# A change to a kernel

A Trainium2 kernel in Tile for eight cores. Each change is traced through the code before it is run; then its result is given, and at the end why.

## The reference

~~~python
import numpy as np
import jax
import jax.numpy as jnp
def _softmax(x, axis=-1):
    return jax.nn.softmax(x, axis=axis)
def _gelu(x):
    return jax.nn.gelu(x, approximate=True)
def _silu(x):
    return jax.nn.silu(x)
def _sigmoid(x):
    return jax.nn.sigmoid(x)
def _layernorm(x, axis=-1, eps=1e-05):
    m = jnp.mean(x, axis=axis, keepdims=True)
    v = jnp.var(x, axis=axis, keepdims=True)
    return (x - m) / jnp.sqrt(v + eps)
def _scatter_add(tgt, idx, src, axis=0):
    return tgt.at[idx].add(src)
def _segment_sum(src, seg, n):
    return jax.ops.segment_sum(src, seg, n)
kernel_name = 'mk_macaron_d1_jaxref_r8_598669'
def setup_float32(seed: int=0):
    np.random.seed(seed)
    _w = jnp.asarray
    def _L0_attn_setup():
        import jax, jax.numpy as jnp
        import numpy as np
        B_SZ, L, H, P = (4, 512, 128, 128)
        R_MIN, R_MAX, MAX_PHASE = (0.0, 1.0, 6.28)
        key = jax.random.key(0)
        ks = jax.random.split(key, 8)
        inputs = jax.random.normal(ks[0], (B_SZ, L, H), dtype=jnp.float32)
        u1 = jax.random.uniform(ks[1], (P,))
        nu = -0.5 * jnp.log(u1 * (R_MAX ** 2 - R_MIN ** 2) + R_MIN ** 2)
        nu_log = jnp.log(nu)
        u2 = jax.random.uniform(ks[2], (P,))
        theta_log = jnp.log(MAX_PHASE * u2)
        B_re = jax.random.normal(ks[3], (P, H)) * jnp.sqrt(0.5 / P)
        B_im = jax.random.normal(ks[4], (P, H)) * jnp.sqrt(0.5 / P)
        C_re = jax.random.normal(ks[5], (H, P)) * jnp.sqrt(1.0 / H)
        C_im = jax.random.normal(ks[6], (H, P)) * jnp.sqrt(1.0 / H)
        D = jax.random.normal(ks[7], (H,))
        diag_lambda = jnp.exp(-jnp.exp(nu_log) + 1j * jnp.exp(theta_log))
        gamma_log = jnp.log(jnp.sqrt(1.0 - jnp.abs(diag_lambda) ** 2))
        return {'inputs': inputs, 'nu_log': nu_log.astype(jnp.float32), 'theta_log': theta_log.astype(jnp.float32), 'B_re': B_re.astype(jnp.float32), 'B_im': B_im.astype(jnp.float32), 'C_re': C_re.astype(jnp.float32), 'C_im': C_im.astype(jnp.float32), 'D': D.astype(jnp.float32), 'gamma_log': gamma_log.astype(jnp.float32)}
    _L0_attn_in = _L0_attn_setup()
    def _L0_ffn_setup():
        import jax, jax.numpy as jnp
        import numpy as np
        DIM = 128
        HIDDEN = 512
        N_EXPERTS = 8
        K = 2
        TEMP = 1.0
        def _expert_ffn(xf, wa, ba, wb, bb):
            h = xf @ wa.T + ba
            h1, h2 = jnp.split(h, 2, axis=-1)
            h = jax.nn.silu(h1) * h2
            return h @ wb.T + bb
        key = jax.random.key(0)
        ks = jax.random.split(key, 7)
        s = 0.02
        x = jax.random.normal(ks[0], (4, 256, DIM), dtype=jnp.float32)
        router_w = jax.random.normal(ks[1], (N_EXPERTS, DIM), dtype=jnp.float32) * s
        router_b = jnp.zeros((N_EXPERTS,), dtype=jnp.float32)
        w1 = jax.random.normal(ks[2], (N_EXPERTS, 2 * HIDDEN, DIM), dtype=jnp.float32) * s
        b1 = jnp.zeros((N_EXPERTS, 2 * HIDDEN), dtype=jnp.float32)
        w2 = jax.random.normal(ks[3], (N_EXPERTS, DIM, HIDDEN), dtype=jnp.float32) * s
        b2 = jnp.zeros((N_EXPERTS, DIM), dtype=jnp.float32)
        return {'x': x, 'router_w': router_w, 'router_b': router_b, 'w1': w1, 'b1': b1, 'w2': w2, 'b2': b2}
    _L0_ffn_in = _L0_ffn_setup()
    _d = {'L0_attn_inputs': _L0_attn_in['inputs'], 'L0_attn_nu_log': _L0_attn_in['nu_log'], 'L0_attn_theta_log': _L0_attn_in['theta_log'], 'L0_attn_B_re': _L0_attn_in['B_re'], 'L0_attn_B_im': _L0_attn_in['B_im'], 'L0_attn_C_re': _L0_attn_in['C_re'], 'L0_attn_C_im': _L0_attn_in['C_im'], 'L0_attn_D': _L0_attn_in['D'], 'L0_attn_gamma_log': _L0_attn_in['gamma_log'], 'L0_ffn_router_w': _L0_ffn_in['router_w'], 'L0_ffn_router_b': _L0_ffn_in['router_b'], 'L0_ffn_w1': _L0_ffn_in['w1'], 'L0_ffn_b1': _L0_ffn_in['b1'], 'L0_ffn_w2': _L0_ffn_in['w2'], 'L0_ffn_b2': _L0_ffn_in['b2']}
    _x0 = _d['L0_attn_inputs']
    _d['L0_attn_inputs'] = jax.random.normal(jax.random.fold_in(jax.random.key(0), 1), (4, 1024, 128), dtype=_x0.dtype)
    del _x0
    return _d
def reference_float32(L0_attn_inputs, L0_attn_nu_log, L0_attn_theta_log, L0_attn_B_re, L0_attn_B_im, L0_attn_C_re, L0_attn_C_im, L0_attn_D, L0_attn_gamma_log, L0_ffn_router_w, L0_ffn_router_b, L0_ffn_w1, L0_ffn_b1, L0_ffn_w2, L0_ffn_b2):
    def _L0_attn_ref(inputs, nu_log, theta_log, B_re, B_im, C_re, C_im, D, gamma_log):
        import jax, jax.numpy as jnp
        import numpy as np
        B_SZ, L, H, P = (4, 512, 128, 128)
        R_MIN, R_MAX, MAX_PHASE = (0.0, 1.0, 6.28)
        batch_size, input_length, _ = inputs.shape
        Lambda = jnp.exp(-jnp.exp(nu_log) + 1j * jnp.exp(theta_log))
        Bmat = B_re + 1j * B_im
        Cmat = C_re + 1j * C_im
        gamma = jnp.exp(gamma_log)
        B_norm = Bmat * gamma[:, None]
        def apply_step(elem_i, elem_j):
            a_i, bu_i = elem_i
            a_j, bu_j = elem_j
            return (a_j * a_i, a_j * bu_i + bu_j)
        Ls = jnp.broadcast_to(Lambda, (batch_size, input_length, Lambda.shape[0]))
        Bu = jnp.einsum('ph,blh->blp', B_norm, inputs.astype(B_norm.dtype))
        _, xs = jax.lax.associative_scan(apply_step, (Ls, Bu), axis=1)
        Cx = jnp.einsum('hp,blp->blh', Cmat, xs).real
        Du = D * inputs
        return Cx + Du
    def _L0_ffn_ref(x, router_w, router_b, w1, b1, w2, b2):
        import jax, jax.numpy as jnp
        import numpy as np
        DIM = 128
        HIDDEN = 512
        N_EXPERTS = 8
        K = 2
        TEMP = 1.0
        def _expert_ffn(xf, wa, ba, wb, bb):
            h = xf @ wa.T + ba
            h1, h2 = jnp.split(h, 2, axis=-1)
            h = jax.nn.silu(h1) * h2
            return h @ wb.T + bb
        b, t, d = x.shape
        logits = (x @ router_w.T + router_b) / TEMP
        topk_val, topk_idx = jax.lax.top_k(logits, K)
        weights = jax.nn.softmax(topk_val, axis=-1)
        xf = x.reshape(-1, d)
        outs = jax.vmap(_expert_ffn, in_axes=(None, 0, 0, 0, 0))(xf, w1, b1, w2, b2)
        outs = jnp.transpose(outs, (1, 0, 2))
        idx = topk_idx.reshape(-1, K)
        gathered = jnp.take_along_axis(outs, idx[:, :, None], axis=1)
        combined = (gathered * weights.reshape(-1, K, 1)).sum(axis=1)
        return combined.reshape(b, t, d)
    x = L0_attn_inputs
    x = x + 0.5 * _L0_ffn_ref(_layernorm(x, axis=-1), L0_ffn_router_w, L0_ffn_router_b, L0_ffn_w1, L0_ffn_b1, L0_ffn_w2, L0_ffn_b2)
    x = x + _L0_attn_ref(_layernorm(x, axis=-1), L0_attn_nu_log, L0_attn_theta_log, L0_attn_B_re, L0_attn_B_im, L0_attn_C_re, L0_attn_C_im, L0_attn_D, L0_attn_gamma_log)
    x = x + 0.5 * _L0_ffn_ref(_layernorm(x, axis=-1), L0_ffn_router_w, L0_ffn_router_b, L0_ffn_w1, L0_ffn_b1, L0_ffn_w2, L0_ffn_b2)
    return x
_drawn_inputs = setup_float32
def setup_float32(seed=0):
    import zlib
    import numpy as np
    out = dict(_drawn_inputs(seed))
    spreads = {'L0_ffn_router_b': (0.0, 0.355), 'L0_ffn_b1': (0.0, 0.8), 'L0_ffn_b2': (0.0, 0.1)}
    factors = {'L0_ffn_w1': 8.0, 'L0_ffn_w2': 8.0}
    for name, (base, spread) in spreads.items():
        noise = np.random.default_rng([zlib.crc32(name.encode()), seed]).standard_normal(out[name].shape)
        drawn = base * np.exp(spread * noise) if base else spread * noise
        out[name] = jnp.asarray(drawn.astype(out[name].dtype))
    for name, factor in factors.items():
        out[name] = (out[name] * factor).astype(out[name].dtype)
    return out
def setup_inputs():
    return {k: jnp.asarray(v).astype(jnp.bfloat16) for k, v in setup_float32(0).items()}
def reference(**inputs):
    out = reference_float32(**{k: v.astype(jnp.float32) for k, v in inputs.items()})
    return jax.tree.map(lambda v: v.astype(jnp.bfloat16), out)
~~~

## The kernel

This version passes the check below.

~~~python
import contextlib
import math
import concourse.bass as bass
from concourse import mybir
F32 = mybir.dt.float32
F16 = mybir.dt.float16
BF16 = mybir.dt.bfloat16
ACT = mybir.ActivationFunctionType
OP = mybir.AluOpType
AX = mybir.AxisListType
ET = mybir.EngineType
P = 128
Q = P - 1
E = 8
NB = 4
GROUPS = [list(range(8))]
MAGIC = 12582912.0
TRANSPOSES = ((1, (0,)), (1, (1,)), (2, (0, 1)), (1, (2, 3)), (2, (2, 3)), (1, (4, 5)), (1, (6, 7)), (2, (4, 5, 6, 7)))
POOL_TINY = 142
WARM = 10
URGENT = {-40: 0, -39: 0.5, -38: 1, -37: 0.5, -80: 1}
BOUNCE = ("r3",)
AHEAD = {"DVE": 0, "ACT": 300, "POOL": 200, "PE": 50}
XD = ("r0", "r1", "R0", "R1", "R3")
NORM_V = ("r0", "l1", "R0", "R1", "R2")
OFF1, OFF2 = (0, 2, 4, 6), (1, 3, 5)
YLEAD, P2OFF, RPR, STEP1, STEP2 = 2, 1.1, -8, 8, 6
SLOTS = {"p1": 2, "p2": 2, "y": 1, "m": 3, "sl": 5, "hh": 8, "p2s": 2}
def bc(ap, d, n):
    ap = ap.unsqueeze(d)
    shape = list(ap.shape)
    shape[d] = n
    return ap.broadcast_to(shape)
def input_shard_spec():
    return {"L0_attn_inputs": (None, ("core_a", "core_b", "hbm"), None)}
class Plan:
    CROSS = 200
    LAT = {
        ("ACT", "DVE"): 152, ("ACT", "POOL"): 180, ("ACT", "PE"): 200, ("ACT", "ACT"): 135,
        ("DVE", "ACT"): 200, ("DVE", "POOL"): 155, ("DVE", "PE"): 195, ("DVE", "DVE"): 127,
        ("POOL", "ACT"): 110, ("POOL", "DVE"): 110, ("POOL", "PE"): 110, ("POOL", "POOL"): 106,
        ("PE", "PE"): 0,
    }
    FILL = 105
    def __init__(self):
        self.tasks, self.writers, self.at = [], {}, {}
        self.alloc, self.users, self.free = {}, {}, {}
    def add(self, opts, r=(), w=(), pr=0, ps=None):
        k = len(self.tasks)
        self.tasks.append((opts, tuple(r), tuple(w), pr, ps))
        for key in w:
            self.writers.setdefault(key, []).append(k)
        for key in set(r) | set(w):
            self.users.setdefault(key, []).append(k)
    def place(self):
        n = len(self.tasks)
        deps = []
        for k, (opts, r, w, pr, ps) in enumerate(self.tasks):
            d = set()
            for key in r:
                ws = self.writers.get(key, [])
                assert ws or key in self.at, key
                d.update(ws)
            for key in w:
                d.update(j for j in self.writers[key] if j < k)
            deps.append(d - {k})
        start, done, eng_of = {}, {}, {}
        free = dict(self.free)
        holders = {tag: [None] * c for tag, c in SLOTS.items()}
        todo = set(range(n))
        users_left = {}
        order = []
        def slot_time(tag):
            best = None
            for h in holders[tag]:
                if h is None:
                    return 0
                us = self.users[h]
                if all(u in done for u in us):
                    t = max(done[u] for u in us) + self.CROSS
                    best = t if best is None else min(best, t)
            return best
        while any(self.tasks[k][3] < 900 for k in todo):
            best = None
            for k in todo:
                opts, r, w, pr, ps = self.tasks[k]
                if pr >= 900 and free.get("PE", 0) > 9000:
                    continue
                if any(j not in done for j in deps[k]):
                    continue
                st = 0
                if ps is not None:
                    st = slot_time(ps[1])
                    if st is None:
                        continue
                base = max([st] + [self.at[key] for key in r if key in self.at])
                for o, (eng, cost, fn) in enumerate(opts):
                    t = base
                    for j in deps[k]:
                        t = max(t, done[j] + self.LAT.get((eng_of[j], eng), self.CROSS))
                    t = max(t, free.get(eng, 0))
                    c = (t - AHEAD.get(eng, 0) * URGENT.get(pr, 0), pr, o, k, t)
                    if best is None or c < best:
                        best = c
            assert best is not None, [self.tasks[k][1:4] for k in sorted(todo)][:5]
            _, pr, o, k, t = best
            opts, r, w, _, ps = self.tasks[k]
            eng, cost, fn = opts[o]
            if callable(cost):
                cost = cost(t)
            if eng == "PE" and t > free.get("PE", 0) + 10:
                cost += self.FILL
            if ps is not None:
                key, tag = ps[0], ps[1]
                hs = holders[tag]
                pick = None
                for i, h in enumerate(hs):
                    tt = 0 if h is None else (max(done[u] for u in self.users[h]) if all(u in done for u in self.users[h]) else None)
                    if tt is not None and (pick is None or tt < pick[0]):
                        pick = (tt, i)
                hs[pick[1]] = key
            start[k], done[k], eng_of[k] = t, t + cost, eng
            free[eng] = t + cost
            todo.discard(k)
            order.append((t, len(order), k, o))
        self.order = sorted(order)
        return max(done.values())
def kernel(tc, ins, outs):
    nc = tc.nc
    out = outs[0]
    x_in = ins["L0_attn_inputs"]
    v, s, g, pe, sp = nc.vector, nc.scalar, nc.gpsimd, nc.tensor, nc.sync
    with contextlib.ExitStack() as st_:
        en = st_.enter_context
        const = en(tc.sbuf_pool(name="const", bufs=1))
        pools = {
            "sl": en(tc.sbuf_pool(name="psl", bufs=SLOTS["sl"])),
            "p2s": en(tc.sbuf_pool(name="pp2s", bufs=SLOTS["p2s"])),
            "hh": en(tc.sbuf_pool(name="phh", bufs=SLOTS["hh"])),
        }
        for tag in ("p1", "p2", "y", "m"):
            pools[tag] = en(tc.psum_pool(name="ps_" + tag, bufs=SLOTS[tag]))
        en(tc.manual_schedule(engines={ET.Pool, ET.SP, ET.PE, ET.Activation, ET.DVE}))
        pl_ = Plan()
        tl = {}
        def sb(key, shape, dt):
            tl[key] = const.tile(shape, dt, name=key.replace(".", "_"))
            return tl[key]
        def pe_cost(cols, n=1):
            return lambda t: cols / (1.2 if t < 7000 else 1.95) + n
        def act_cost(n, ptr=False, sbuf=False):
            return (93 if sbuf else 50) + n / 1.2 + (94 if ptr else 0)
        def dve(n, rate=0.96, extra=0):
            return 65 + n / rate + extra
        def add(eng, cost, fn, r=(), w=(), pr=0, ps=None):
            pl_.add([(eng, cost, fn)], r, w, pr, ps)
        s.preload_act_table(ACT.Exp)
        xb = sb("xb", [P, NB, P], BF16)
        xs = x_in[:, :, :].rearrange("b p d -> p b d")
        sp.dma_start(out=xb[:, 0:1], in_=xs[:, 0:1])
        rwn = sb("rwn", [E, P], BF16)
        vec = sb("vec", [P, 4], BF16)
        for i, k in enumerate(("nu_log", "theta_log", "gamma_log")):
            s.dma_start(out=vec[:, i : i + 1], in_=ins["L0_attn_" + k][:].unsqueeze(1))
        s.dma_start(out=rwn[:], in_=ins["L0_ffn_router_w"][:, :])
        rb = sb("rb", [E, 1], BF16)
        b2n = sb("b2n", [E, P], BF16)
        lrn = sb("lrn", [P, 4, P], BF16)
        pl_.at["x0"], pl_.at["rwn"], pl_.at["vec"] = 2200, 3800, 3400
        for i in range(1, NB):
            pl_.at[f"x{i}"] = 4500
        w1T, w2T = {}, {}
        when = 4500
        for k, es in TRANSPOSES:
            n = len(es)
            if k == 1:
                t = sb(f"w1T{es[0]}", [P, 1, n * 1024], BF16)
                sp.dma_start_transpose(out=t[:], in_=ins["L0_ffn_w1"][es[0] : es[0] + n].rearrange("e h d -> (e h) d"))
            else:
                t = sb(f"w2T{es[0]}", [P, 4, n * P], BF16)
                sp.dma_start_transpose(out=t[:], in_=ins["L0_ffn_w2"][es[0] : es[0] + n].rearrange("e d h -> (e d) h"))
            for i, e in enumerate(es):
                if k == 1:
                    w1T[e] = t[:, 0, i * 1024 : (i + 1) * 1024]
                else:
                    w2T[e] = t[:, :, i * P : (i + 1) * P]
                pl_.at[f"w{k}T{e}"] = when
            size = n * (2 if k == 1 else 1)
            if k == 1 and es[0] == 0:
                sp.dma_start(out=xb[:, 1:4], in_=xs[:, 1:4])
                when += 100
            when += 1180 if size <= 2 else 2004
        pl_.at["loaded"] = when + 500
        pl_.free["SP"] = when - 1500
        w1f = sb("w1f", [P, E, 1024], F16)
        ident = sb("ident", [P, P], F32)
        cmat = sb("cmat", [P, P], BF16)
        x1t = sb("x1t", [P, 2, NB, P], F16)
        NI = P + 8
        io = sb("io", [P, NI], F32)
        nhalf = sb("nhalf", [P, 2], F32)
        identb = sb("identb", [P, P], BF16)
        ident16 = sb("ident16", [P, P], F16)
        sel = sb("sel", [E, E, P], F16)
        rwf = sb("rwf", [E, P], F32)
        rwT = sb("rwT", [P, E], F32)
        def pool_dma(key, fn, pr):
            add("POOL", 531, fn, w=[key + "'"], pr=pr)
            add("DMA" + key, 2000, lambda: None, r=[key + "'"], w=[key], pr=pr)
        add("POOL", 135, lambda: g.memset(ident[:], 1.0), w=["id0"], pr=-100)
        add("POOL", 238, lambda: g.affine_select(out=ident[:], in_=ident[:], pattern=[[-1, P]], compare_op=OP.is_equal, fill=0.0, base=0, channel_multiplier=1), r=["id0"], w=["ident"], pr=-99)
        pool_dma("rb", lambda: g.dma_start(out=rb[:], in_=ins["L0_ffn_router_b"][:].unsqueeze(1)), -97)
        pool_dma("b1row", lambda: g.dma_start(out=w1f[Q:P], in_=ins["L0_ffn_b1"][:, :].unsqueeze(0)), -96)
        add("POOL", 238, lambda: g.affine_select(out=cmat[:], in_=ident[:], pattern=[[0, P]], compare_op=OP.not_equal, fill=-1.0, base=-Q, channel_multiplier=1), r=["ident"], w=["cmat"], pr=-98.5)
        def iotas():
            g.iota(io[:, :P], pattern=[[1, P]], base=0, channel_multiplier=0, allow_small_or_imprecise_dtypes=True)
            g.iota(io[:, P:], pattern=[[-128, 8]], base=128 * 7, channel_multiplier=0, allow_small_or_imprecise_dtypes=True)
        add("POOL", 260, iotas, w=["io"], pr=-94)
        pool_dma("b2n", lambda: g.dma_start(out=b2n[:], in_=ins["L0_ffn_b2"][:, :]), -93)
        add("POOL", 455, lambda: g.memset(x1t[:, 1], 1.0), w=["x1s1"], pr=-70)
        pool_dma("D", lambda: g.dma_start(out=vec[:, 3:4], in_=ins["L0_attn_D"][:].unsqueeze(1)), -72)
        for i, k in enumerate(("B_re", "B_im", "C_re", "C_im")):
            pool_dma("lrn" + str(i), lambda i=i, k=k: g.dma_start(out=lrn[:, i], in_=ins["L0_attn_" + k][:, :]), -71)
        add("DVE", 70, lambda: v.memset(nhalf[:], -0.5), w=["nhalf"], pr=-100)
        epst = sb("epst", [P, 1], F32)
        add("DVE", 70, lambda: v.memset(epst[:], 1e-5), w=["epst"], pr=-100)
        x32s = sb("x32s", [P, 3, P], F32)
        add("DVE", 470, lambda: v.memset(x32s[:], 1.0), w=["x32s"], pr=-98)
        add("DVE", 541, lambda: v.memset(x1t[:, 0], 1.0), w=["x1s0"], pr=-99)
        add("DVE", 135, lambda: v.tensor_copy(out=identb[:], in_=ident[:]), r=["ident"], w=["identb"], pr=-60)
        add("DVE", 135, lambda: v.tensor_copy(out=ident16[:], in_=ident[:]), r=["ident"], w=["ident16"], pr=-85)
        add("ACT", 947, lambda: s.activation(out=sel[:], in_=ident[:E, :E].unsqueeze(2).broadcast_to([E, E, P]), func=ACT.Copy), r=["ident"], w=["sel"], pr=-99)
        add("DVE", 135, lambda: v.tensor_scalar(out=rwf[:], in0=rwn[:], scalar1=0.5, scalar2=None, op0=OP.mult), r=["rwn"], w=["rwf0"], pr=-90)
        add("DVE", 135, lambda: v.tensor_scalar(out=rwf[:, :Q], in0=rwf[:, :Q], scalar1=rwf[:, Q:], scalar2=None, op0=OP.subtract), r=["rwf0"], w=["rwf1"], pr=-90)
        add("DVE", 70, lambda: v.tensor_scalar(out=rwf[:, Q:], in0=rb[:], scalar1=0.5, scalar2=None, op0=OP.mult), r=["rb", "rwf1"], w=["rwf"], pr=-90)
        def new(key, tag, shape, dt):
            tl[key] = pools[tag].tile(shape, dt, name=tag, tag=tag)
            return tl[key]
        def prw():
            pe.transpose(new("prw", "m", [P, E], F32)[:], rwf[:], ident[:E, :E])
        add("PE", 60, prw, r=["rwf", "ident"], w=["prw"], pr=-90, ps=("prw", "m"))
        add("DVE", 73, lambda: v.tensor_copy(out=rwT[:], in_=tl["prw"][:]), r=["prw"], w=["rwT"], pr=-90)
        warm = sb("warm", [P, 512], BF16)
        add("DVE", 141, lambda: v.memset(warm[:], 0.0), w=["warm"], pr=-101)
        def warm_up():
            t = new("wps", "m", [P, 512], F32)
            for _ in range(9):
                pe.matmul(t[:], lhsT=warm[:, :P], rhs=warm[:], start=True, stop=True)
        add("PE", 9 * 428, warm_up, r=["warm"], w=["wps"], pr=-200, ps=("wps", "m"))
        for i in range(WARM):
            key = f"wps{i}"
            add("PE", pe_cost(512), lambda key=key: pe.matmul(new(key, "m", [P, 512], F32)[:], lhsT=warm[:, :P], rhs=warm[:], start=True, stop=True), r=["warm", "wps"], w=[key], pr=900 + i, ps=(key, "m"))
        ex = sb("ex", [P, 3], F32)
        nnu = sb("nnu", [P, 2], F32)
        th = sb("th", [P, 1], F32)
        r0 = sb("r0", [P, 2, P], F32)
        r1 = sb("r1", [P, P], F32)
        wm = sb("wm", [P, 7], F32)
        ang = sb("ang", [P, 2, NI], F32)
        rnd = sb("rnd", [P, 2, NI], F32)
        trig = sb("trig", [P, 2, NI], F32)
        trg = sb("trg", [P, 2, P], F16)
        tr16 = sb("tr16", [P, 2, P], F16)
        wtab = sb("wtab", [P, 2, 16], F32)
        wc = sb("wc", [P, 2, E], F32)
        lrT = sb("lrT", [P, 6, P], BF16)
        dD = sb("dD", [P, P], F16)
        df = sb("df", [P, 1], F32)
        TP = -92
        add("ACT", 96, lambda: s.activation(out=ex[:], in_=vec[:, 0:3], func=ACT.Exp), r=["vec"], w=["ex"], pr=TP)
        def nnus():
            v.tensor_scalar(out=nnu[:, 0:1], in0=ex[:, 0:1], scalar1=-1.0, scalar2=None, op0=OP.mult)
            v.tensor_scalar(out=nnu[:, 1:2], in0=ex[:, 0:1], scalar1=128.0, scalar2=None, op0=OP.mult)
            v.tensor_scalar(out=th[:], in0=ex[:, 1:2], scalar1=1.0 / (2 * math.pi), scalar2=None, op0=OP.mult)
        add("DVE", 210, nnus, r=["ex"], w=["nnu"], pr=TP)
        def exps():
            s.activation(out=r1[:], in_=io[:, :P], func=ACT.Exp, bias=nnu[:, 0:1], scale=nnu[:, 0:1])
            s.activation(out=wm[:], in_=io[:, P : P + 7], func=ACT.Exp, bias=nnu[:, 1:2], scale=nnu[:, 0:1])
            s.preload_act_table_set("silu_and_others")
        add("ACT", 387 + 286 + 1283, exps, r=["nnu", "io"], w=["exps"], pr=TP)
        LP = -50
        add("POOL", 594, lambda: g.tensor_scalar(out=ang[:, 0], in0=io[:], scalar1=th[:], scalar2=None, op0=OP.mult), r=["nnu", "io"], w=["ang0"], pr=LP)
        add("POOL", 512, lambda: g.tensor_scalar(out=ang[:, 1], in0=ang[:, 0], scalar1=0.25, scalar2=None, op0=OP.add), r=["ang0"], w=["ang1"], pr=LP)
        add("POOL", 1079, lambda: g.tensor_scalar(out=rnd[:], in0=ang[:], scalar1=MAGIC, scalar2=MAGIC, op0=OP.add, op1=OP.subtract), r=["ang1"], w=["rnd"], pr=LP)
        add("POOL", 712, lambda: g.tensor_tensor(out=ang[:], in0=ang[:], in1=rnd[:], op=OP.subtract), r=["rnd"], w=["ang2"], pr=LP)
        add("ACT", 320, lambda: s.activation(out=trig[:], in_=ang[:], func=ACT.Sin, scale=6.283184), r=["ang2", "exps"], w=["trig"], pr=LP)
        add("POOL", 241, lambda: g.memset(r0[:], 0.0), w=["r0z"], pr=LP)
        add("POOL", 335, lambda: g.tensor_copy(out=r0[:, :, 1:], in_=r1[:, 0:1].unsqueeze(1).broadcast_to([P, 2, P - 1])), r=["r0z", "exps"], w=["r0"], pr=LP)
        add("POOL", 894, lambda: g.tensor_scalar(out=trg[:], in0=trig[:, :, :P], scalar1=ex[:, 2:3], scalar2=None, op0=OP.mult), r=["trig"], w=["trg"], pr=LP)
        add("POOL", 336, lambda: g.tensor_copy(out=tr16[:], in_=trig[:, :, :P]), r=["trig"], w=["tr16"], pr=LP)
        add("POOL", 55, lambda: g.memset(wtab[:], 0.0), w=["wtz"], pr=LP)
        add("POOL", 171, lambda: g.tensor_tensor(out=wtab[:, :, :7], in0=trig[:, :, P : P + 7], in1=bc(wm[:], 1, 2), op=OP.mult), r=["trig", "wtz"], w=["wtab"], pr=LP)
        add("POOL", 124, lambda: g.tensor_copy(out=df[:], in_=vec[:, 3:4]), r=["D"], w=["df"], pr=LP)
        add("POOL", 574, lambda: g.tensor_scalar(out=dD[:], in0=ident[:], scalar1=df[:], scalar2=None, op0=OP.mult), r=["df", "ident"], w=["dD"], pr=LP)
        pid = v.partition_id()
        add("DVE", 77, lambda: v.tensor_copy(out=wc[:], in_=wtab[:, :, bass.ds(7 - pid, E)]), r=["wtab"], w=["wc"], pr=LP)
        def plr():
            t = new("plr", "m", [P, 4, P], BF16)
            for i in range(4):
                pe.transpose(t[:, i], lrn[:, i], identb[:])
        add("PE", pe_cost(512, 4), plr, r=["lrn0", "lrn1", "lrn2", "lrn3", "identb"], w=["plr"], pr=LP, ps=("plr", "m"))
        add("ACT", 478, lambda: s.activation(out=lrT[:, 0:4], in_=tl["plr"][:], func=ACT.Copy), r=["plr"], w=["lrT"], pr=LP)
        add("POOL", 812, lambda: g.tensor_scalar(out=lrT[:, 4:6], in0=lrT[:, 2:4], scalar1=-1.0, scalar2=None, op0=OP.mult), r=["lrT"], w=["lrN"], pr=LP)
        def prep(e):
            for h in range(2):
                hs = slice(h * 512, h * 512 + 512)
                key, tag = f"pf{e}.{h}", f"p{h + 1}"
                def mm(key=key, tag=tag, hs=hs):
                    pe.matmul(new(key, tag, [P, 512], F32)[:], lhsT=cmat[:], rhs=w1T[e][:, hs], start=True, stop=True)
                add("PE", pe_cost(512), mm, r=[f"w1T{e}", "cmat"], w=[key], pr=e - 1.5, ps=(key, tag))
                pl_.add(
                    [
                        ("ACT", 478, lambda key=key, hs=hs: s.activation(out=w1f[:Q, e, hs], in_=tl[key][:Q], func=ACT.Copy)),
                        ("DVE", 598, lambda key=key, hs=hs: v.tensor_copy(out=w1f[:Q, e, hs], in_=tl[key][:Q])),
                    ],
                    r=[key],
                    w=[f"w1f{e}.{h}"],
                    pr=e - 1.5,
                )
        def layernorm(n, src, skey, pr, dt=F32):
            st, mv = sb(n + ".st", [P, 6], F32), sb(n + ".mv", [P, 2], F32)
            ve, rs, nm, xn = sb(n + ".ve", [P, 1], F32), sb(n + ".rs", [P, 1], F32), sb(n + ".nm", [P, 1], F32), sb(n + ".xn", [P, P], dt)
            add("DVE", 202, lambda: v.bn_stats(out=st[:], in_=src()), r=[skey], w=[n + ".st"], pr=pr)
            add("DVE", 75, lambda: v.bn_aggr(out=mv[:], in_=st[:]), r=[n + ".st"], w=[n + ".mv"], pr=pr)
            add("POOL", POOL_TINY, lambda: g.tensor_tensor(out=ve[:], in0=mv[:, 1:2], in1=epst[:], op=OP.add), r=[n + ".mv", "epst"], w=[n + ".ve"], pr=pr)
            add("POOL", 505, lambda: g.tensor_tensor(out=rs[:], in0=ve[:], in1=nhalf[:, 0:1], op=OP.pow), r=[n + ".ve", "nhalf"], w=[n + ".rs"], pr=pr)
            if n not in NORM_V:
                add("POOL", 233, lambda: g.tensor_scalar(out=nm[:], in0=mv[:, 0:1], scalar1=rs[:], scalar2=-1.0, op0=OP.mult, op1=OP.mult), r=[n + ".rs"], w=[n + ".nm"], pr=pr)
                add("ACT", 387, lambda: s.activation(out=xn[:], in_=src(), func=ACT.Identity, scale=rs[:], bias=nm[:]), r=[n + ".nm", skey, "exps"], w=[n + ".xn"], pr=pr)
            else:
                add("DVE", 256, lambda: v.tensor_scalar(out=xn[:], in0=src(), scalar1=mv[:, 0:1], scalar2=rs[:], op0=OP.subtract, op1=OP.mult), r=[n + ".rs", skey], w=[n + ".xn"], pr=pr)
            idt, ikey = (ident, "ident") if dt == F32 else (ident16, "ident16")
            add("PE", pe_cost(256 if dt == F32 else 128), lambda: pe.transpose(new(n + ".pt", "m", [P, P], dt)[:], xn[:], idt[:]), r=[n + ".xn", ikey], w=[n + ".pt"], pr=pr, ps=(n + ".pt", "m"))
        def route(n, src, skey, x1_, x1key, pr):
            layernorm(n, src, skey, pr)
            x32 = x32s[:, (int(n[1]) + (n[0] == "R")) % 3]
            mx, sm = sb(n + ".mx", [P, 8], F32), sb(n + ".sm", [P, 1], F32)
            tn, gt = sb(n + ".tn", [P, E], F32), sb(n + ".gt", [P, E], F16)
            g16, xg = sb(n + ".g16", [E, P], F16), sb(n + ".xg", [P, E, P], F16)
            add("ACT", 158, lambda: s.activation(out=x32[:Q], in_=tl[n + ".pt"][:Q], func=ACT.Copy), r=[n + ".pt", "x32s"], w=[n + ".x32"], pr=pr)
            add("ACT", 158, lambda: s.activation(out=x1_[:Q], in_=tl[n + ".pt"][:Q], func=ACT.Copy), r=[n + ".pt", x1key], w=[n + ".x1"], pr=pr + 0.01)
            mk = sb(n + ".mk", [P, E], F32)
            def ml():
                pe.matmul(new(n + ".pl", "m", [P, E], F32)[:], lhsT=x32, rhs=rwT[:], start=True, stop=True)
            add("PE", 60, ml, r=[n + ".x32", "rwT"], w=[n + ".pl"], pr=pr, ps=(n + ".pl", "m"))
            add("DVE", 77, lambda: v.max(out=mx[:], in_=tl[n + ".pl"][:]), r=[n + ".pl"], w=[n + ".mx"], pr=pr)
            add("DVE", 130, lambda: v.tensor_scalar(out=sm[:], in0=mx[:, 0:1], scalar1=mx[:, 1:2], scalar2=-1.0, op0=OP.add, op1=OP.mult), r=[n + ".mx"], w=[n + ".sm"], pr=pr)
            add("ACT", 160, lambda: s.activation(out=tn[:], in_=tl[n + ".pl"][:], func=ACT.Tanh, scale=2.0, bias=sm[:]), r=[n + ".sm", n + ".pl", "exps"], w=[n + ".t0"], pr=pr)
            add("DVE", 138, lambda: v.tensor_scalar(out=mk[:], in0=tl[n + ".pl"][:], scalar1=mx[:, 1:2], scalar2=None, op0=OP.is_ge), r=[n + ".mx", n + ".pl"], w=[n + ".mk"], pr=pr + 0.01)
            add("DVE", 77, lambda: v.scalar_tensor_tensor(out=gt[:], in0=tn[:], scalar=1.0, in1=mk[:], op0=OP.add, op1=OP.mult), r=[n + ".t0", n + ".mk"], w=[n + ".gt"], pr=pr)
            add("PE", pe_cost(128), lambda: pe.transpose(new(n + ".pg", "m", [E, P], F16)[:], gt[:], ident16[:]), r=[n + ".gt", "ident16"], w=[n + ".pg"], pr=pr, ps=(n + ".pg", "m"))
            add("ACT", 158, lambda: s.activation(out=g16[:], in_=tl[n + ".pg"][:], func=ACT.Copy, scale=0.5), r=[n + ".pg"], w=[n + ".g16"], pr=pr)
            if n in BOUNCE:
                gd, gb = nc.dram_tensor(n + "gd", (E, P), F16, kind="Internal"), sb(n + ".gb", [P, E, P], F16)
                add("SP", 450, lambda: sp.dma_start(out=gd[:, :], in_=g16[:]), r=[n + ".g16"], w=[n + ".gq"], pr=pr)
                add("NETa" + n, 2000, lambda: None, r=[n + ".gq"], w=[n + ".gd"], pr=pr)
                add("SP", 450, lambda: sp.dma_start(out=gb[:], in_=bc(gd[:, :], 0, P)), r=[n + ".gd"], w=[n + ".gr"], pr=pr)
                add("NETb" + n, 2200, lambda: None, r=[n + ".gr"], w=[n + ".gb"], pr=pr)
                for e0 in range(0, E, 4):
                    add(
                        "DVE",
                        332,
                        lambda e0=e0: v.tensor_tensor(out=xg[:, e0 : e0 + 4], in0=gb[:, e0 : e0 + 4], in1=bc(x1_, 1, 4), op=OP.mult),
                        r=[n + ".gb", n + ".x1"],
                        w=[n + f".xg{e0}"],
                        pr=pr + 0.02,
                    )
                return
            for e0 in range(0, E, 4):
                key = n + f".pb{e0}"
                def mm(e0=e0, key=key):
                    t = new(key, "m", [P, 4, P], F32)
                    for j in range(4):
                        pe.matmul(t[:, j], lhsT=sel[:, e0 + j], rhs=g16[:], start=True, stop=True)
                add("PE", pe_cost(512, 4), mm, r=[n + ".g16", "sel"], w=[key], pr=pr + 0.02, ps=(key, "m"))
                if n in XD:
                    add(
                        "DVE",
                        602,
                        lambda e0=e0, key=key: v.tensor_tensor(out=xg[:, e0 : e0 + 4], in0=tl[key][:], in1=bc(x1_, 1, 4), op=OP.mult),
                        r=[key, n + ".x1"],
                        w=[n + f".xg{e0}"],
                        pr=pr + 0.02,
                    )
                    continue
                gb = sb(n + f".gb{e0}", [P, 4, P], F16)
                add("ACT", 478, lambda key=key, gb=gb: s.activation(out=gb[:], in_=tl[key][:], func=ACT.Copy), r=[key], w=[n + f".gb{e0}"], pr=pr + 0.02)
                add(
                    "DVE",
                    332,
                    lambda e0=e0, gb=gb: v.tensor_tensor(out=xg[:, e0 : e0 + 4], in0=gb[:], in1=bc(x1_, 1, 4), op=OP.mult),
                    r=[n + f".gb{e0}", n + ".x1"],
                    w=[n + f".xg{e0}"],
                    pr=pr + 0.02,
                )
        def moe(n, rn, x1_, pr):
            for e in range(E):
                u = f"{n}.{e}"
                def m1(e=e, u=u):
                    t = new(u + ".p1", "p1", [P, 4, P], F32)
                    for j in range(4):
                        pe.matmul(t[:, j], lhsT=w1f[:, e, j * P : (j + 1) * P], rhs=x1_, start=True, stop=True)
                def m2(e=e, u=u):
                    t = new(u + ".p2", "p2", [P, 4, P], F32)
                    for j in range(4):
                        pe.matmul(t[:, j], lhsT=w1f[:, e, 512 + j * P : 512 + (j + 1) * P], rhs=tl[rn + ".xg"][:, e], start=True, stop=True)
                def my(e=e, u=u):
                    if e == 0:
                        y = new(n + ".y", "y", [P, P], F32)
                        pe.matmul(y[:], lhsT=tl[rn + ".g16"][:], rhs=b2n[:], start=True, stop=False)
                    y, hh = tl[n + ".y"], tl[u + ".hh"]
                    for j in range(4):
                        pe.matmul(y[:], lhsT=hh[:, j], rhs=w2T[e][:, j], start=False, stop=e == E - 1 and j == 3)
                q = pr + e
                add("PE", pe_cost(512, 4), m1, r=[f"w1f{e}.0", "b1row", rn + ".x1"], w=[u + ".p1"], pr=q, ps=(u + ".p1", "p1"))
                add("PE", pe_cost(512, 4), m2, r=[f"w1f{e}.1", "b1row", rn + f".xg{e // 4 * 4}"], w=[u + ".p2"], pr=q + P2OFF, ps=(u + ".p2", "p2"))
                add("ACT", 478, lambda u=u: s.activation(out=new(u + ".sl", "sl", [P, 4, P], F16)[:], in_=tl[u + ".p1"][:], func=ACT.Silu), r=[u + ".p1", "exps"], w=[u + ".sl"], pr=q, ps=(u + ".sl", "sl"))
                if n != "m0" and e in (OFF1 if n[0] == "m" else OFF2):
                    add("ACT", 478, lambda u=u: s.activation(out=new(u + ".p2s", "p2s", [P, 4, P], F16)[:], in_=tl[u + ".p2"][:], func=ACT.Copy), r=[u + ".p2"], w=[u + ".p2s"], pr=q, ps=(u + ".p2s", "p2s"))
                    add(
                        "POOL",
                        1107,
                        lambda u=u: g.tensor_tensor(out=new(u + ".hh", "hh", [P, 4, P], F16)[:], in0=tl[u + ".p2s"][:], in1=tl[u + ".sl"][:], op=OP.mult),
                        r=[u + ".p2s", u + ".sl"],
                        w=[u + ".hh"],
                        pr=q,
                        ps=(u + ".hh", "hh"),
                    )
                else:
                    add(
                        "DVE",
                        602,
                        lambda u=u: v.tensor_tensor(out=new(u + ".hh", "hh", [P, 4, P], F16)[:], in0=tl[u + ".p2"][:], in1=tl[u + ".sl"][:], op=OP.mult),
                        r=[u + ".p2", u + ".sl"],
                        w=[u + ".hh"],
                        pr=q,
                        ps=(u + ".hh", "hh"),
                    )
                add(
                    "PE",
                    pe_cost(640 if e == 0 else 512, 4),
                    my,
                    r=[u + ".hh", f"w2T{e}", rn + ".g16", "b2n"],
                    w=[n + ".y"],
                    pr=q - YLEAD,
                    ps=(n + ".y", "y") if e == 0 else None,
                )
        def resid(n, yn, src, skey, dt, pr):
            o = sb(n, [P, P], dt)
            add("DVE", 202, lambda: v.scalar_tensor_tensor(out=o[:], in0=tl[yn][:], scalar=0.5, in1=src(), op0=OP.mult, op1=OP.add), r=[yn, skey], w=[n], pr=pr)
            return o
        every = [sb(f"every{i}", [16, P], F32) for i in range(NB)]
        ends = [sb(f"ends{i}", [2, P], F32) for i in range(NB)]
        oev = [sb(f"oev{i}", [P, 8 * P], BF16) for i in range(NB)]
        box = {}
        def lru(i, x1, xkey, pr):
            n = f"l{i}"
            layernorm(n, lambda: x1[:], xkey, pr, dt=F16)
            x16, u16 = sb(n + ".x16", [P, P], F16), sb(n + ".u16", [P, 2, P], F16)
            mc, ms, vv = sb(n + ".mc", [P, 2, P], F16), sb(n + ".ms", [P, 2, P], F16), sb(n + ".vv", [P, 2, P], F16)
            z, zf = sb(n + ".z", [P, 2, P], F32), sb(n + ".zf", [P, 2, P], F16)
            a1, a2, tq, q = sb(n + ".a1", [P, 8, 2], F32), sb(n + ".a2", [P, 8, 2], F32), sb(n + ".tq", [P, 8, 2], F32), sb(n + ".q", [P, 2], F32)
            zc, zs = sb(n + ".zc", [P, 2, P], F16), sb(n + ".zs", [P, 2, P], F16)
            x2 = sb(f"x2_{i}", [P, P], F32)
            add("ACT", 158, lambda: s.activation(out=x16[:], in_=tl[n + ".pt"][:], func=ACT.Copy), r=[n + ".pt"], w=[n + ".x16"], pr=pr)
            def mu():
                t = new(n + ".pu", "m", [P, 2, P], F32)
                for c in range(2):
                    pe.matmul(t[:, c], lhsT=lrT[:, c], rhs=x16[:], start=True, stop=True)
            add("PE", pe_cost(256, 2), mu, r=[n + ".x16", "lrT"], w=[n + ".pu"], pr=pr, ps=(n + ".pu", "m"))
            add("ACT", 264, lambda: s.activation(out=u16[:], in_=tl[n + ".pu"][:], func=ACT.Copy), r=[n + ".pu"], w=[n + ".u16"], pr=pr)
            add("DVE", 202, lambda: v.tensor_tensor(out=mc[:], in0=u16[:], in1=bc(trg[:, 1], 1, 2), op=OP.mult), r=[n + ".u16", "trg"], w=[n + ".mc"], pr=pr)
            add("DVE", 202, lambda: v.tensor_tensor(out=ms[:], in0=u16[:], in1=bc(trg[:, 0], 1, 2), op=OP.mult), r=[n + ".u16", "trg"], w=[n + ".ms"], pr=pr)
            def fv():
                v.tensor_tensor(out=vv[:, 0], in0=mc[:, 0], in1=ms[:, 1], op=OP.add)
                v.tensor_tensor(out=vv[:, 1], in0=mc[:, 1], in1=ms[:, 0], op=OP.subtract)
            add("DVE", 270, fv, r=[n + ".mc", n + ".ms"], w=[n + ".vv"], pr=pr)
            def fz():
                v.tensor_tensor_scan(
                    out=z[:].rearrange("p a t -> p (a t)"),
                    data0=r0[:].rearrange("p a t -> p (a t)"),
                    data1=vv[:].rearrange("p a t -> p (a t)"),
                    initial=0.0,
                    op0=OP.mult,
                    op1=OP.add,
                )
            add("DVE", 582, fz, r=[n + ".vv", "r0"], w=[n + ".z"], pr=pr)
            add("PE", pe_cost(256), lambda: pe.transpose(new(n + ".pn", "m", [2, P], F32)[:], z[:, :, P - 1], ident[:]), r=[n + ".z", "ident"], w=[n + ".pn"], pr=pr, ps=(n + ".pn", "m"))
            add("ACT", 158, lambda: s.activation(out=ends[i][:], in_=tl[n + ".pn"][:], func=ACT.Copy), r=[n + ".pn"], w=[n + ".ends"], pr=pr)
            def send():
                cc = box["cc"]
                inc = cc.remote_dma_broadcast_einops(every[i][:], ends[i][:], remote_sem=cc.sems[i], repeat="R p f -> S (R p) f")
                cc.wait_inc(cc.sems[i], inc, acquire=[every[i][:]])
            add("POOL", 100, send, r=[n + ".ends", "cc"], w=[n + ".sent"], pr=pr)
            add(f"NET{i}", 3000, lambda: None, r=[n + ".sent"], w=[n + ".ev"], pr=pr)
            def mq():
                t = new(n + ".pq", "m", [P, 8, 2], F32)
                pe.transpose(t[:].rearrange("p c k -> p (c k)"), every[i][:], ident[:16, :16])
            add("PE", 70, mq, r=[n + ".ev"], w=[n + ".pq"], pr=pr, ps=(n + ".pq", "m"))
            add("DVE", 85, lambda: v.tensor_tensor(out=a1[:], in0=tl[n + ".pq"][:], in1=bc(wc[:, 1], 2, 2), op=OP.mult), r=[n + ".pq", "wc"], w=[n + ".a1"], pr=pr)
            add("DVE", 85, lambda: v.tensor_tensor(out=a2[:], in0=tl[n + ".pq"][:], in1=bc(wc[:, 0], 2, 2), op=OP.mult), r=[n + ".pq", "wc"], w=[n + ".a2"], pr=pr)
            def ft():
                v.tensor_tensor(out=tq[:, :, 0:1], in0=a1[:, :, 0:1], in1=a2[:, :, 1:2], op=OP.subtract)
                v.tensor_tensor(out=tq[:, :, 1:2], in0=a1[:, :, 1:2], in1=a2[:, :, 0:1], op=OP.add)
            add("DVE", 155, ft, r=[n + ".a1", n + ".a2"], w=[n + ".tq"], pr=pr)
            add("DVE", 85, lambda: v.tensor_reduce(out=q[:], in_=tq[:].rearrange("p c k -> p k c"), op=OP.add, axis=AX.X), r=[n + ".tq"], w=[n + ".q"], pr=pr)
            for a in range(2):
                add(
                    "DVE",
                    263,
                    lambda a=a: v.scalar_tensor_tensor(out=zf[:, a], in0=r1[:], scalar=q[:, a : a + 1], in1=z[:, a], op0=OP.mult, op1=OP.add),
                    r=[n + ".q", n + ".z", "exps"],
                    w=[n + f".zf{a}"],
                    pr=pr,
                )
            add("DVE", 202, lambda: v.tensor_tensor(out=zc[:], in0=zf[:], in1=bc(tr16[:, 1], 1, 2), op=OP.mult), r=[n + ".zf0", n + ".zf1", "tr16"], w=[n + ".zc"], pr=pr)
            add("DVE", 202, lambda: v.tensor_tensor(out=zs[:], in0=zf[:], in1=bc(tr16[:, 0], 1, 2), op=OP.mult), r=[n + ".zf0", n + ".zf1", "tr16"], w=[n + ".zs"], pr=pr)
            def mo():
                t = new(n + ".pc", "m", [P, P], F32)
                cre, ncre, ncim = lrT[:, 2], lrT[:, 4], lrT[:, 5]
                pe.matmul(t[:], lhsT=x16[:], rhs=dD[:], start=True, stop=False)
                pe.matmul(t[:], lhsT=zc[:, 0], rhs=cre, start=False, stop=False)
                pe.matmul(t[:], lhsT=zc[:, 1], rhs=ncim, start=False, stop=False)
                pe.matmul(t[:], lhsT=zs[:, 1], rhs=ncre, start=False, stop=False)
                pe.matmul(t[:], lhsT=zs[:, 0], rhs=ncim, start=False, stop=True)
            add("PE", pe_cost(640, 5), mo, r=[n + ".zc", n + ".zs", "lrN", "dD"], w=[n + ".pc"], pr=pr, ps=(n + ".pc", "m"))
            add("DVE", 202, lambda: v.tensor_tensor(out=x2[:], in0=tl[n + ".pc"][:], in1=x1[:], op=OP.add), r=[n + ".pc", xkey], w=[f"x2_{i}"], pr=pr)
            return x2
        def open_cc():
            box["cc"] = en(tc.collective(replica_groups=GROUPS, shared_outs=[t[:] for t in every + oev], sems=2 * NB))
        add("POOL", 1100, open_cc, r=["loaded"], w=["cc"], pr=50)
        for e in range(E):
            prep(e)
        for i in range(NB):
            src = lambda i=i: xb[:, i]
            route(f"r{i}", src, f"x{i}", x1t[:, 0, i], "x1s0", -80 + i if i == 0 else RPR + STEP1 * (i - 1))
        for i in range(NB):
            moe(f"m{i}", f"r{i}", x1t[:, 0, i], STEP1 * i)
        for i in range(NB):
            x1 = resid(f"x1_{i}", f"m{i}.y", lambda i=i: xb[:, i], f"x{i}", F32, -40 + i)
            x2 = lru(i, x1, f"x1_{i}", -40 + i)
            route(f"R{i}", lambda x2=x2: x2[:], f"x2_{i}", x1t[:, 1, i], "x1s1", -40 + i)
            moe(f"M{i}", f"R{i}", x1t[:, 1, i], STEP1 * 3 + 8 + STEP2 * i)
            o = resid(f"o{i}", f"M{i}.y", lambda x2=x2: x2[:], f"x2_{i}", BF16, -40 + i)
            def fin(i=i, o=o):
                cc = box["cc"]
                inc = cc.remote_dma_broadcast_einops(oev[i][:], o[:], remote_sem=cc.sems[NB + i], repeat="R (a b) f -> S (R a) (b f)", sizes={"a": 16, "b": 8})
                cc.wait_inc(cc.sems[NB + i], inc, acquire=[oev[i][:]])
                sp.dma_start(out=out[i].rearrange("(r a b) d -> (r a) (b d)", r=8, b=8), in_=oev[i][:])
            add("POOL", 100, fin, r=[f"o{i}", "cc"], w=[f"fin{i}"], pr=-40 + i)
        total = pl_.place()
        print("planned", total)
        for t, _, k, o in pl_.order:
            pl_.tasks[k][0][o][2]()
~~~

## The check

Each version is built for the chip and then run in the instruction-level simulator with its race detector on. The run must end, and the outputs must be finite and agree with the reference within bounds. A version can fail by a data race, a semaphore race, a deadlock, NaN or inf, wrong values, a read of memory that it has not written, or a refusal by the build. The simulator fills memory that was never written with NaN and refuses most reads of bytes that still belong to an earlier tile. Tile gives a tile its slot at its first write; tiles of one tag take their slots in the order in which the code first writes them, while other ready work may be reordered; a deadlock over slots is found when the kernel is built. The race detector takes semaphore waits and drains, with what follows from them, as order. Queue order serves between TensorE's matmuls and transposes, except in the row-tile case below; on another engine it does not order a compute instruction's write after an earlier compute instruction's read, whatever the distance. It also counts as data races, when nothing orders them, two engines on one PSUM bank and 32-partition quadrant, reads included; two matmuls from different row tiles of one tiling mode into one bank and quadrant; and two Pool instructions in which different Q7 cores both read or both write the same 16 partitions, the cores being counted from each operand's start partition. A wait on an engine's compute instruction covers its earlier compute instructions. Most reads of SBUF or PSUM bytes last written under another tensor's name are refused, padding included.

## Change 1, to the kernel above

~~~diff
--- before.py
+++ after.py
@@ -231,8 +231,8 @@
         add("DVE", 135, lambda: v.tensor_copy(out=ident16[:], in_=ident[:]), r=["ident"], w=["ident16"], pr=-85)
         add("ACT", 947, lambda: s.activation(out=sel[:], in_=ident[:E, :E].unsqueeze(2).broadcast_to([E, E, P]), func=ACT.Copy), r=["ident"], w=["sel"], pr=-99)
         add("DVE", 135, lambda: v.tensor_scalar(out=rwf[:], in0=rwn[:], scalar1=0.5, scalar2=None, op0=OP.mult), r=["rwn"], w=["rwf0"], pr=-90)
-        add("DVE", 135, lambda: v.tensor_scalar(out=rwf[:, :Q], in0=rwf[:, :Q], scalar1=rwf[:, Q:], scalar2=None, op0=OP.subtract), r=["rwf0"], w=["rwf1"], pr=-90)
-        add("DVE", 70, lambda: v.tensor_scalar(out=rwf[:, Q:], in0=rb[:], scalar1=0.5, scalar2=None, op0=OP.mult), r=["rb", "rwf1"], w=["rwf"], pr=-90)
+        add("DVE", 135, lambda: v.tensor_scalar(out=rwf[:, :Q], in0=rwf[:, :Q], scalar1=1.0, scalar2=None, op0=OP.mult), r=["rwf0"], w=["rwf1"], pr=-90)
+        add("DVE", 70, lambda: v.tensor_scalar(out=rwf[:, Q:], in0=rwn[:, Q:], scalar1=0.5, scalar2=None, op0=OP.mult), r=["rb", "rwf1"], w=["rwf"], pr=-90)
         def new(key, tag, shape, dt):
             tl[key] = pools[tag].tile(shape, dt, name=tag, tag=tag)
             return tl[key]
@@ -337,7 +337,7 @@
             mx, sm = sb(n + ".mx", [P, 8], F32), sb(n + ".sm", [P, 1], F32)
             tn, gt = sb(n + ".tn", [P, E], F32), sb(n + ".gt", [P, E], F16)
             g16, xg = sb(n + ".g16", [E, P], F16), sb(n + ".xg", [P, E, P], F16)
-            add("ACT", 158, lambda: s.activation(out=x32[:Q], in_=tl[n + ".pt"][:Q], func=ACT.Copy), r=[n + ".pt", "x32s"], w=[n + ".x32"], pr=pr)
+            add("ACT", 158, lambda: s.activation(out=x32, in_=tl[n + ".pt"][:], func=ACT.Copy), r=[n + ".pt", "x32s"], w=[n + ".x32"], pr=pr)
             add("ACT", 158, lambda: s.activation(out=x1_[:Q], in_=tl[n + ".pt"][:Q], func=ACT.Copy), r=[n + ".pt", x1key], w=[n + ".x1"], pr=pr + 0.01)
             mk = sb(n + ".mk", [P, E], F32)
             def ml():
~~~

### Trace

1. Hunks in order.
   - Hunk 1, first line: `rwf[:, :Q]`, an [8,127] F32 SBUF slice, is now multiplied by 1.0 in place; it no longer has `rwf[:, Q:]` subtracted.
   - Hunk 1, second line: `rwf[:, Q:]`, [8,1], is now 0.5 times `rwn[:, Q:]` (BF16) instead of 0.5 times `rb[:]`. The plan keys `rb` and `rwf1` stay.
   - Hunk 2: ACT now writes all 128 partitions of `x32` from `tl[n + ".pt"][:]`, where it wrote the first 127. `x32` is one of three [128,128] F32 slots of `x32s`. Pools, PSUM tags, semaphores and plan tasks keep their counts.

2. Operands. Both hunk 1 instructions are single-source VectorE `tensor_scalar` ops in SBUF starting at partition 0, with fp32 immediates. An [8,1] BF16 input converts on load into F32 output. In hunk 2, ScalarE reads PSUM [128,128] F32 and writes SBUF [128,128] F32, start partition 0 on both sides. `out=x32` is already an indexed slice, and the matmul also passes it as `lhsT=x32`. All legal.

3. Is any byte read before it is written? `rwn` is loaded whole by `s.dma_start(out=rwn[:], ...)`, and the earlier op `in0=rwn[:]` already read column 127. `rwf` is fully written by key `rwf0`, so its in-place read is covered. Partition 127 of `n.pt` comes from `pe.transpose(new(n + ".pt", "m", [P, P], dt)[:], xn[:], idt[:])`, whose output covers 128x128, and `xn` is written in full. No NaN enters here.

4. Could the wider ACT write race? Slots run r0→0, r1→1, r2→2, r3→0, then R0→1, R1→2, R2→0, R3→1. Slot 0 is rewritten by r3 after the r0 matmul read it. The old code made the same crossing on partitions 0..126, and Tile derives the ACT-after-PE wait from tile accesses. Partition 127 adds a write after the DVE `memset(x32s[:], 1.0)`, the instruction partitions 0..126 already had to follow. Tile tracks that too. The second ACT copy reads the same PSUM bank on the same engine as the first.

5. Does dropping the read of `rb` strand a wait? The DVE op was the only reader of `rb[:]`: the other mentions are its allocation, its `pool_dma` and the plan key. The DMA still lands in a constant tile of its own that nobody else writes. The planner key `rb` affects order only, so no cycle arises; whatever wait Tile attached to the DVE read goes, with no reader left needing it.

6. What does the router matmul now compute? Formerly, for d < 127, `rwT[d]` = 0.5·(w[d] − w[127]), and row 127 = 0.5·bias against a row of ones in `x32`. A layernormed row sums to zero, so x[127] = −Σ x[d], and this equals 0.5·(w·x + bias). Now row d is 0.5·w[d] for every d, 127 included, because `rwf[:, Q:]` holds 0.5·w[127] and `x32[127]` holds the real x[127]. The product is 0.5·w·x. The weight part is algebraically the same; the removed subtraction and the replaced ones row are consistent with each other.

7. Where does the router bias enter instead? Following `n.pl`: `v.max` gives `mx`, `sm` is minus the sum of the top two, Tanh takes `scale=2.0, bias=sm[:]`, and `mk` compares with `mx[:, 1:2]`. None adds a bias. `x1_[:Q]` keeps its ones row, but that serves `b1row` in `w1f[Q:P]`; `b2n` is the expert output bias. The router bias is therefore absent.

8. Is that bias zero in the test? `_L0_ffn_setup` makes it zeros, but the redefined `setup_float32` has `'L0_ffn_router_b': (0.0, 0.355)`; with base 0 the draw is 0.355 times normal noise. The weight logits have standard deviation about 0.02·√128 ≈ 0.226. The missing term exceeds what remains, so for many tokens the top two experts change, and for the others the gate weight shifts.

9. How large is the effect? w1 has scale 0.16, giving hidden values near 0.16·√128 ≈ 1.8. With w2 also at 0.16 over 512 hidden units, an expert output is of the order of several units, halved and added to an x of order 1. Swapped experts differ by about that much, and both MoE passes use `rwT`. The values stay finite: tanh is bounded and normalisation is untouched.

10. Weighing: no race, hang, unwritten read or illegal operand follows from the changed lines. The one fault is certain on every schedule: logits lack the nonzero router bias, so routing and gates are wrong. The forecast is a completed run with finite outputs far from the reference.

Verdict before the run: it gives wrong values (chance of passing: 3 in 100).

### Result

The version gave wrong values.

~~~text
AssertionError: relative error 1.016937e+00 > 2e-2
assert 1.0169374071342165 < 0.02
~~~

## Trying a fix

Steps 7 and 8 found it: the relative error 1.0169 against 2e-2 comes from router logits without `rb`. A repair must add 0.5·bias before `v.max`, while `x32` keeps all 128 real rows; a second matmul into `n.pl` serves every later reader.

~~~diff
--- before.py
+++ after.py
@@ -233,5 +233,13 @@
         add("DVE", 135, lambda: v.tensor_scalar(out=rwf[:], in0=rwn[:], scalar1=0.5, scalar2=None, op0=OP.mult), r=["rwn"], w=["rwf0"], pr=-90)
         add("DVE", 135, lambda: v.tensor_scalar(out=rwf[:, :Q], in0=rwf[:, :Q], scalar1=1.0, scalar2=None, op0=OP.mult), r=["rwf0"], w=["rwf1"], pr=-90)
-        add("DVE", 70, lambda: v.tensor_scalar(out=rwf[:, Q:], in0=rwn[:, Q:], scalar1=0.5, scalar2=None, op0=OP.mult), r=["rb", "rwf1"], w=["rwf"], pr=-90)
+        rbf = sb("rbf", [E, 1], F32)
+        rbd = sb("rbd", [E, E], F32)
+        ones = sb("ones", [E, P], F32)
+        def router_bias():
+            v.tensor_scalar(out=rwf[:, Q:], in0=rwn[:, Q:], scalar1=0.5, scalar2=None, op0=OP.mult)
+            v.memset(ones[:], 1.0)
+            v.tensor_scalar(out=rbf[:], in0=rb[:], scalar1=0.5, scalar2=None, op0=OP.mult)
+            v.tensor_scalar(out=rbd[:], in0=ident[:E, :E], scalar1=rbf[:], scalar2=None, op0=OP.mult)
+        add("DVE", 350, router_bias, r=["rb", "rwf1", "ident"], w=["rwf"], pr=-90)
         def new(key, tag, shape, dt):
             tl[key] = pools[tag].tile(shape, dt, name=tag, tag=tag)
@@ -342,5 +350,7 @@
             mk = sb(n + ".mk", [P, E], F32)
             def ml():
-                pe.matmul(new(n + ".pl", "m", [P, E], F32)[:], lhsT=x32, rhs=rwT[:], start=True, stop=True)
+                t = new(n + ".pl", "m", [P, E], F32)
+                pe.matmul(t[:], lhsT=ones[:], rhs=rbd[:], start=True, stop=False)
+                pe.matmul(t[:], lhsT=x32, rhs=rwT[:], start=False, stop=True)
             add("PE", 60, ml, r=[n + ".x32", "rwT"], w=[n + ".pl"], pr=pr, ps=(n + ".pl", "m"))
             add("DVE", 77, lambda: v.max(out=mx[:], in_=tl[n + ".pl"][:]), r=[n + ".pl"], w=[n + ".mx"], pr=pr)
~~~

Ones times diag(0.5·bias) puts 0.5·bias[e] in every token's row, and the main matmul adds 0.5·w·x, so the original logits return. The group of 8 rows followed by 128 rows copies `my`, which already passes. Three small SBUF tiles are added and no PSUM slot. Remaining risks are a shifted plan order and a token near a tie; both look small, since the `rwf` key still precedes `prw` and `ml`. Chance of passing: 91 in 100.

The patched version passed the check.

The run confirms that the outputs agree again within bounds with the new bias matmul in place; the patched version was not run on a chip. The patch cures the fault and keeps the unfolded weights and the full `x32` copy. It gives up the single-matmul router: each `n.pl` now takes two. The multiply by 1.0, the second write of `rwf[:, Q:]` and the memset of `x32s` are left without use.

## Why change 1 failed

The reference computes `x @ router_w.T + router_b`. Folded into one row of the router matmul, as before the change, the bias needs both a row that holds it and a row of ones. Before the change, row 127 of `rwT` was half the bias, and row 127 of `x32` stayed at ones because the copy wrote `x32[:Q]` only. The change replaced both rows and added the bias nowhere else. A chip would compute the same wrong logits, because the fault is arithmetic and depends on no schedule.

The trace in hindsight. Steps 6 to 8 decided it, and they hold. The recounts hold too: 0.02·√128 is 0.226, 0.16·√128 is 1.81, and the `x32s` slots run 0, 1, 2, 0 and then 1, 2, 0, 1. In the failing version `rb` had no reader left; the patched version reads it again for `rbf`.

Step 9 estimated the size loosely; an error of about 1 fits it. The failing run ended in a value comparison and reported no NaN, race or build refusal, in line with steps 2 to 5. The patched version passes with the wider ACT copy still in place.

To carry over. When a change puts something else in a row that carried a bias, or in the row of ones that it met, look for where the bias enters afterwards. If it enters nowhere, the kernel is wrong for any bias that changes the result; the test's final setup tells whether the check can see it.
